# Regrouped start-up semaphore declarations and named operand lists in two matmul helpers of the fused conditioning and MoE kernel

A Trainium2 kernel in raw Bass, reviewed for correctness before it was run.

## The reference

~~~python
import numpy as np
import jax
import jax.numpy as jnp
def _softmax(x, axis=-1):
    return jax.nn.softmax(x, axis=axis)
def _gelu(x):
    return jax.nn.gelu(x, approximate=True)
def _silu(x):
    return jax.nn.silu(x)
def _sigmoid(x):
    return jax.nn.sigmoid(x)
def _layernorm(x, axis=-1, eps=1e-05):
    m = jnp.mean(x, axis=axis, keepdims=True)
    v = jnp.var(x, axis=axis, keepdims=True)
    return (x - m) / jnp.sqrt(v + eps)
def _scatter_add(tgt, idx, src, axis=0):
    return tgt.at[idx].add(src)
def _segment_sum(src, seg, n):
    return jax.ops.segment_sum(src, seg, n)
kernel_name = 'mk_adaln_ffn_d1_seqx_r8_f6dec9'
def setup_inputs(seed: int=0):
    np.random.seed(seed)
    _w = jnp.asarray
    def _rec_inputs():
        import jax
        import jax.numpy as jnp
        _rk = jax.random.key(seed)
        x = -8.015e-05 + 0.9999 * jax.random.normal(jax.random.fold_in(_rk, 1), (128, 32, 256), jnp.float32)
        _lenS = 32 - jax.random.randint(jax.random.fold_in(_rk, 7), (128,), 0, max(1, 32 // 4) + 1, jnp.int32)
        _lenS2 = 32 - jax.random.randint(jax.random.fold_in(_rk, 8), (128,), 0, max(1, 32 // 4) + 1, jnp.int32)
        cond_1024 = 0.00191187 + 0.999416 * jax.random.normal(jax.random.fold_in(_rk, 11), (128, 128), jnp.float32)
        return (x, cond_1024)
    x, cond_1024 = _rec_inputs()
    def _L0_cond_setup():
        import jax, jax.numpy as jnp
        import numpy as np
        B, N, V_DIM, Q_DIM = (32, 100, 256, 128)
        key = jax.random.key(seed)
        k1, k2, k3, k4 = jax.random.split(key, 4)
        v = jax.random.normal(k1, (B, N, V_DIM), dtype=jnp.float32)
        q = jax.random.normal(k2, (B, Q_DIM), dtype=jnp.float32)
        W3 = jax.random.normal(k3, (Q_DIM, V_DIM), dtype=jnp.float32) * (1.0 / np.sqrt(Q_DIM))
        b3 = jnp.zeros((V_DIM,), dtype=jnp.float32)
        W2 = jax.random.normal(k4, (V_DIM, V_DIM), dtype=jnp.float32) * (1.0 / np.sqrt(V_DIM))
        b2 = jnp.zeros((V_DIM,), dtype=jnp.float32)
        return {'v': v, 'q': q, 'W3': W3, 'b3': b3, 'W2': W2, 'b2': b2}
    _L0_cond_all = _L0_cond_setup()
    _L0_cond_in = {k: v for k, v in _L0_cond_all.items() if k in ('W3', 'b3', 'W2', 'b2')}
    del _L0_cond_all
    def _L0_ffn_setup():
        import jax, jax.numpy as jnp
        import numpy as np
        B, S, H, I, E, F, K, R, TOPK = (1, 128, 256, 176, 64, 8, 8, 8, 6)
        ISH = 2 * I
        def _fused_linear(x, W, qa, qb, scale, w):
            out = x @ W.T
            a = jnp.einsum('th,krh->tkr', x, qa)
            b = jnp.einsum('tkr,khr->tkh', a, qb)
            mix = jnp.einsum('tkh,tk->th', b, w)
            return out + scale[None, :] * mix
        def _moe_forward(hidden_states, gate_weight, inv_mapping, mask_up_W, gate_W, gate_qa, gate_qb, gate_scale, up_W, up_qa, up_qb, up_scale, down_W, down_qa, down_qb, down_scale, sh_gate_W, sh_up_W, sh_down_W):
            b, s, h = hidden_states.shape
            x = hidden_states.reshape(-1, h)
            T = x.shape[0]
            scores = jax.nn.softmax(x @ gate_weight.T, axis=-1)
            topk_w, topk_idx = jax.lax.top_k(scores, TOPK)
            w_dense = jnp.zeros((T, E), x.dtype).at[jnp.arange(T)[:, None], topk_idx].add(topk_w)
            flat = w_dense[:, inv_mapping]
            scalar = flat.sum(-1)
            soft = jax.nn.softmax(jnp.where(flat == 0, -1000000000.0, flat), axis=-1)
            def expert(muW, gW, gqa, gqb, gs, uW, uqa, uqb, us, dW, dqa, dqb, ds, w):
                xe = x + w @ muW.T
                gate = jax.nn.silu(_fused_linear(xe, gW, gqa, gqb, gs, w))
                up = _fused_linear(xe, uW, uqa, uqb, us, w)
                return _fused_linear(gate * up, dW, dqa, dqb, ds, w)
            outs = jax.vmap(expert, in_axes=(0,) * 13 + (1,))(mask_up_W, gate_W, gate_qa, gate_qb, gate_scale, up_W, up_qa, up_qb, up_scale, down_W, down_qa, down_qb, down_scale, soft)
            y = jnp.einsum('fth,tf->th', outs, scalar).reshape(b, s, h)
            sh = jax.nn.silu(hidden_states @ sh_gate_W.T) * (hidden_states @ sh_up_W.T) @ sh_down_W.T
            return y + sh
        key = jax.random.key(seed)
        ks = jax.random.split(key, 20)
        g = lambda k, shape, s=0.02: jax.random.normal(k, shape, jnp.float32) * s
        return {'hidden_states': jax.random.normal(ks[0], (B, S, H), jnp.float32), 'gate_weight': g(ks[1], (E, H)), 'inv_mapping': jnp.arange(E, dtype=jnp.int32).reshape(F, K), 'mask_up_W': g(ks[2], (F, H, K)), 'gate_W': g(ks[3], (F, I, H)), 'gate_qa': g(ks[4], (F, K, R, H)), 'gate_qb': g(ks[5], (F, K, I, R)), 'gate_scale': jnp.full((F, I), 0.1, jnp.float32), 'up_W': g(ks[6], (F, I, H)), 'up_qa': g(ks[7], (F, K, R, H)), 'up_qb': g(ks[8], (F, K, I, R)), 'up_scale': jnp.full((F, I), 0.1, jnp.float32), 'down_W': g(ks[9], (F, H, I)), 'down_qa': g(ks[10], (F, K, R, I)), 'down_qb': g(ks[11], (F, K, H, R)), 'down_scale': jnp.full((F, H), 0.1, jnp.float32), 'sh_gate_W': g(ks[12], (ISH, H)), 'sh_up_W': g(ks[13], (ISH, H)), 'sh_down_W': g(ks[14], (H, ISH))}
    _L0_ffn_all = _L0_ffn_setup()
    _L0_ffn_in = {k: v for k, v in _L0_ffn_all.items() if k in ('gate_weight', 'inv_mapping', 'mask_up_W', 'gate_W', 'gate_qa', 'gate_qb', 'gate_scale', 'up_W', 'up_qa', 'up_qb', 'up_scale', 'down_W', 'down_qa', 'down_qb', 'down_scale', 'sh_gate_W', 'sh_up_W', 'sh_down_W')}
    del _L0_ffn_all
    return {'x': x, 'cond_1024': cond_1024, 'L0_cond_W3': _L0_cond_in['W3'], 'L0_cond_b3': _L0_cond_in['b3'], 'L0_cond_W2': _L0_cond_in['W2'], 'L0_cond_b2': _L0_cond_in['b2'], 'L0_ffn_gate_weight': _L0_ffn_in['gate_weight'], 'L0_ffn_inv_mapping': _L0_ffn_in['inv_mapping'], 'L0_ffn_mask_up_W': _L0_ffn_in['mask_up_W'], 'L0_ffn_gate_W': _L0_ffn_in['gate_W'], 'L0_ffn_gate_qa': _L0_ffn_in['gate_qa'], 'L0_ffn_gate_qb': _L0_ffn_in['gate_qb'], 'L0_ffn_gate_scale': _L0_ffn_in['gate_scale'], 'L0_ffn_up_W': _L0_ffn_in['up_W'], 'L0_ffn_up_qa': _L0_ffn_in['up_qa'], 'L0_ffn_up_qb': _L0_ffn_in['up_qb'], 'L0_ffn_up_scale': _L0_ffn_in['up_scale'], 'L0_ffn_down_W': _L0_ffn_in['down_W'], 'L0_ffn_down_qa': _L0_ffn_in['down_qa'], 'L0_ffn_down_qb': _L0_ffn_in['down_qb'], 'L0_ffn_down_scale': _L0_ffn_in['down_scale'], 'L0_ffn_sh_gate_W': _L0_ffn_in['sh_gate_W'], 'L0_ffn_sh_up_W': _L0_ffn_in['sh_up_W'], 'L0_ffn_sh_down_W': _L0_ffn_in['sh_down_W']}
def reference(x, cond_1024, L0_cond_W3, L0_cond_b3, L0_cond_W2, L0_cond_b2, L0_ffn_gate_weight, L0_ffn_inv_mapping, L0_ffn_mask_up_W, L0_ffn_gate_W, L0_ffn_gate_qa, L0_ffn_gate_qb, L0_ffn_gate_scale, L0_ffn_up_W, L0_ffn_up_qa, L0_ffn_up_qb, L0_ffn_up_scale, L0_ffn_down_W, L0_ffn_down_qa, L0_ffn_down_qb, L0_ffn_down_scale, L0_ffn_sh_gate_W, L0_ffn_sh_up_W, L0_ffn_sh_down_W):
    import jax
    import jax.numpy as jnp
    def _L0_cond_ref(v, q, W3, b3, W2, b2):
        import jax, jax.numpy as jnp
        import numpy as np
        B, N, V_DIM, Q_DIM = (32, 100, 256, 128)
        q_emb = jax.nn.relu(q @ W3 + b3)
        n = v.shape[1]
        v_sum = jnp.sum(v, axis=1, keepdims=True)
        x = (n * v + v_sum) * q_emb[:, None, :]
        return jax.nn.relu(x @ W2 + b2)
    def _L0_ffn_ref(hidden_states, gate_weight, inv_mapping, mask_up_W, gate_W, gate_qa, gate_qb, gate_scale, up_W, up_qa, up_qb, up_scale, down_W, down_qa, down_qb, down_scale, sh_gate_W, sh_up_W, sh_down_W):
        import jax, jax.numpy as jnp
        import numpy as np
        B, S, H, I, E, F, K, R, TOPK = (1, 128, 256, 176, 64, 8, 8, 8, 6)
        ISH = 2 * I
        def _fused_linear(x, W, qa, qb, scale, w):
            out = x @ W.T
            a = jnp.einsum('th,krh->tkr', x, qa)
            b = jnp.einsum('tkr,khr->tkh', a, qb)
            mix = jnp.einsum('tkh,tk->th', b, w)
            return out + scale[None, :] * mix
        def _moe_forward(hidden_states, gate_weight, inv_mapping, mask_up_W, gate_W, gate_qa, gate_qb, gate_scale, up_W, up_qa, up_qb, up_scale, down_W, down_qa, down_qb, down_scale, sh_gate_W, sh_up_W, sh_down_W):
            b, s, h = hidden_states.shape
            x = hidden_states.reshape(-1, h)
            T = x.shape[0]
            scores = jax.nn.softmax(x @ gate_weight.T, axis=-1)
            topk_w, topk_idx = jax.lax.top_k(scores, TOPK)
            w_dense = jnp.zeros((T, E), x.dtype).at[jnp.arange(T)[:, None], topk_idx].add(topk_w)
            flat = w_dense[:, inv_mapping]
            scalar = flat.sum(-1)
            soft = jax.nn.softmax(jnp.where(flat == 0, -1000000000.0, flat), axis=-1)
            def expert(muW, gW, gqa, gqb, gs, uW, uqa, uqb, us, dW, dqa, dqb, ds, w):
                xe = x + w @ muW.T
                gate = jax.nn.silu(_fused_linear(xe, gW, gqa, gqb, gs, w))
                up = _fused_linear(xe, uW, uqa, uqb, us, w)
                return _fused_linear(gate * up, dW, dqa, dqb, ds, w)
            outs = jax.vmap(expert, in_axes=(0,) * 13 + (1,))(mask_up_W, gate_W, gate_qa, gate_qb, gate_scale, up_W, up_qa, up_qb, up_scale, down_W, down_qa, down_qb, down_scale, soft)
            y = jnp.einsum('fth,tf->th', outs, scalar).reshape(b, s, h)
            sh = jax.nn.silu(hidden_states @ sh_gate_W.T) * (hidden_states @ sh_up_W.T) @ sh_down_W.T
            return y + sh
        return _moe_forward(hidden_states, gate_weight, inv_mapping, mask_up_W, gate_W, gate_qa, gate_qb, gate_scale, up_W, up_qa, up_qb, up_scale, down_W, down_qa, down_qb, down_scale, sh_gate_W, sh_up_W, sh_down_W)
    x = x + _L0_ffn_ref(_L0_cond_ref(x, cond_1024, L0_cond_W3, L0_cond_b3, L0_cond_W2, L0_cond_b2), L0_ffn_gate_weight, L0_ffn_inv_mapping, L0_ffn_mask_up_W, L0_ffn_gate_W, L0_ffn_gate_qa, L0_ffn_gate_qb, L0_ffn_gate_scale, L0_ffn_up_W, L0_ffn_up_qa, L0_ffn_up_qb, L0_ffn_up_scale, L0_ffn_down_W, L0_ffn_down_qa, L0_ffn_down_qb, L0_ffn_down_scale, L0_ffn_sh_gate_W, L0_ffn_sh_up_W, L0_ffn_sh_down_W)
    return x
_drawn_inputs = setup_inputs
def setup_inputs(seed=0):
    import zlib
    import numpy as np
    out = dict(_drawn_inputs(seed))
    spreads = {'L0_cond_b3': (0.0, 0.1),
     'L0_cond_b2': (0.0, 0.8),
     'L0_ffn_gate_scale': (0.10000000149011612, 0.6),
     'L0_ffn_up_scale': (0.10000000149011612, 0.6),
     'L0_ffn_down_scale': (0.10000000149011612, 0.6)}
    factors = {'L0_ffn_mask_up_W': 64.0,
     'L0_ffn_gate_qa': 8.0,
     'L0_ffn_gate_qb': 8.0,
     'L0_ffn_up_qa': 8.0,
     'L0_ffn_up_qb': 8.0,
     'L0_ffn_down_qa': 8.0,
     'L0_ffn_down_qb': 8.0}
    for name, (base, spread) in spreads.items():
        noise = np.random.default_rng([zlib.crc32(name.encode()), seed]).standard_normal(out[name].shape)
        drawn = base * np.exp(spread * noise) if base else spread * noise
        out[name] = jnp.asarray(drawn.astype(out[name].dtype))
    for name, factor in factors.items():
        out[name] = (out[name] * factor).astype(out[name].dtype)
    return out
~~~

## The kernel before

This version passed the check below.

Parts that the change does not touch are left out, as marked.

~~~python
from contextlib import ExitStack, nullcontext
import concourse.bass as bass
from concourse import mybir
F32 = mybir.dt.float32
F32R = mybir.dt.float32r
I32 = mybir.dt.int32
ALU = mybir.AluOpType
ACT = mybir.ActivationFunctionType
AX = mybir.AxisListType.X
P = 128
BATCH, SEQ, H, COND = 128, 32, 256, 128
TOKENS = BATCH * SEQ
CH = 512
NCH = TOKENS // CH
CB = CH // SEQ
TT = CH // P
KH = H // P
E, F, K, R, TOPK = 64, 8, 8, 8, 6
KR = K * R
I = 176
TAIL = I - P
CW = KR + TAIL
ISH = 2 * I
SB = [(0, ISH - 2 * P), (ISH - 2 * P, P), (ISH - P, P)]
ROUTER = slice(P - E // 2, P)
assert SB[0][1] == ROUTER.start
XA, XGA, XC, XUB, XW = 0, P, 2 * P, 2 * P + CW, 3 * P + CW
QB = KH * XW
QGA, QGC, QUC, QUB = QB, QB + P, QB + P + CW, QB + P + 2 * CW
QW = 2 * P + 2 * CW
DN = QB + QW
SPLIT = DN + 2 * H
PIECES = NCH - 2
PW = -(-SPLIT // (2 * PIECES)) * 2
SPLITW = PW * PIECES
ADR = SPLITW
MU = ADR + 2 * KR
RAWW = MU + KH * P
SGW = 3 * 2 * P
BW2, BSG, BSD = 0, KH * H, KH * H + KH * SGW
BOOT = BSD + 3 * H
CONSTS = P + 3
NEG = -1.0e9
GONE = -3.0e38
ABSENT = 3.0e38
# ... lines 46 to 61 left out
def build(nc, xT, condT, W3, vecs, consts, inv, boot, raw_d, scale_d, outT):
    soft_d = nc.dram_tensor("soft_scratch", (NCH * (E + F), CH), F32, kind="Internal").ap()
    packed_d = nc.dram_tensor("packed_scratch", (NCH * 3 * E, CH), F32, kind="Internal").ap()
    with ExitStack() as ctx:
        def sb(name, cols, dt=F32):
            return ctx.enter_context(nc.sbuf_tensor(name, [P, cols], dt))
# ... lines 68 to 81 left out
        scb = sb("scales", QW + H)
        q = sb("q_emb", KH * BATCH)[:, :].rearrange("p (k b) -> p k b", k=KH)
        cst = sb("consts", CONSTS)
        eye, lomask, rowno = cst[:, 0:P], cst[:, P:P + 1], cst[:, P + 1:P + 3]
        onehot = sb("onehot", 2 * E)
        vec = sb("vectors", 2 * KH)
        seed = sb("table_seed", 2)
        b3s, b2s = vec[:, 0:KH], vec[:, KH:2 * KH]
        tail2 = sb("tail_hi_lo", CH, F32R)
        RA = sb("arena_r", 16 * CH + 2 * SPLITW, F32R)
        FA = sb("arena_f", 13 * CH)
        used = 2 * KH * CH + CH + 5 * TT * E + TT * (E + F) + TT * E + 2 * CH + TT * 8 + 2 * TT + 2 * TT * F + KH * CB
        LEFT = 13 * CH - used - CH
        (W2s, SGs, SDs, xcs, hSs, sfs) = carve(
            RA, [2 * KH * H, 2 * KH * SGW, 2 * 3 * H, 2 * KH * CH, 3 * 2 * CH, 2 * CH])
        W2s = W2s.rearrange("p (s k m) -> p s k m", s=2, k=KH)
        SGs = SGs.rearrange("p (s k m) -> p s k m", s=2, k=KH)
        SDs = SDs.rearrange("p (s b m) -> p s b m", s=2, b=3)
        xcs = xcs.rearrange("p (s k t) -> p s k t", s=2, k=KH)
        hSs = hSs.rearrange("p (b s t) -> p b s t", b=3, s=2)
        sfs = sfs.rearrange("p (s t) -> p s t", s=2)
        (xc_, hf_, RLs, lg, ex, rep, wsel, z, st, wTs, sS, mS, top, sm, rs, gm, gs, vs, _, sTs) = carve(
            FA, [KH * CH, KH * CH, CH, TT * E, TT * E, TT * E, TT * E, TT * E, TT * (E + F), TT * E, CH, CH,
                 TT * 8, TT, TT, TT * F, TT * F, KH * CB, LEFT, CH])
        xc = xc_.rearrange("p (k t) -> p k t", k=KH)
        hf = hf_.rearrange("p (k t) -> p k t", k=KH)
        lg, ex, rep, wsel, z, st, top = (v.rearrange("p (j e) -> p j e", j=TT)
                                         for v in (lg, ex, rep, wsel, z, st, top))
        W3s, cTs, invs = sS[:, 0:H], sS[:, H:H + BATCH], z[:, 0, :].bitcast(I32)
        invf, invn = ex[:, 0, :], ex[:, 1, :]
        SDraw = FA[:, used:used + 3 * H]
        r2 = carve(RA, [CH] * 16 + [2 * SPLITW])
        Vg, Vu, Xg, Xu, Ahi, Alo, Rhi, Rlo = (r2[2 * n:2 * n + 2] for n in range(8))
        Wt = [W_even[:, :].rearrange("p (s m) -> p s m", s=2), r2[16].rearrange("p (s m) -> p s m", s=2)]
        f2 = carve(FA, [CH] * 13)
        wexp, wdn, scl = (f2[2 * n:2 * n + 2] for n in range(3))
        ap, sA, sC, mA, mC, adc, adp = f2[6:13]
        PS = ctx.enter_context(nc.psum_tensor("ps", [P, 8, CH], F32))
        pC, pA, pB, pG, pad, pa = (PS[:, n, :] for n in range(6))
        pY = PS[:, 6:8, :]
        APK = slice(P - 32, P - 32 + 3 * K)
        TAILS = slice(KR, CW)
        def sem(name):
            return ctx.enter_context(nc.semaphore(name))
        def sems(names):
            return [sem(n) for n in names.split()]
        def pairs(names):
            return [[sem(n + "_even"), sem(n + "_odd")] for n in names.split()]
        (q_in, consts_in, x_in, w2_in, sg_in, sd_in, raw_in, soft_out, y_out) = sems(
            "q_in consts_in x_in w2_in sg_in sd_in raw_in soft_out y_out")
        (inv_f, inv_n, inv_w, inv_c, onehot_ok, q_mm, q_ok, boot_hi, w2_lo, boot_lo, xc_hi0, h_hi0, hf0_ok, seed_ok) = sems(
            "inv_f inv_n inv_w inv_c onehot_ok q_mm q_ok boot_hi w2_lo boot_lo xc_hi0 h_hi0 hf0_ok seed_ok")
        (vsum_ok, xsum_ok, xc0_ok, xc_ok, xc_hi, xc_lo, h_mm, hf_ok, h_hi, h_lo, rl_zero, rl_cp, tl_mm, lg_ok) = sems(
            "vsum_ok xsum_ok xc0_ok xc_ok xc_hi xc_lo h_mm hf_ok h_hi h_lo rl_zero rl_cp tl_mm lg_ok")
        (top_ok, absent_ok, rep_ok, dl_ok, ex_ok, sm_ok, rs_ok, wsel_ok, wn_ok, wT_mm, wT_cp, fl_mm) = sems(
            "top_ok absent_ok rep_ok dl_ok ex_ok sm_ok rs_ok wsel_ok wn_ok wT_mm wT_cp fl_mm")
        (z_neg, z_all, tot_ok, gm_ok, z_sub, z_exp, gs_ok, gr_ok, soft_ok, sT_mm, sT_cp, s_hi, s_lo) = sems(
            "z_neg z_all tot_ok gm_ok z_sub z_exp gs_ok gr_ok soft_ok sT_mm sT_cp s_hi s_lo")
        (sg_mm, s_sil, s_mul, s_ahi, s_alo, sy_mm, sy_add) = sems("sg_mm s_sil s_mul s_ahi s_alo sy_mm sy_add")
        a_mm, gA_mm, gB_mm, gC_mm, ad_mm, y_mm = pairs("a_mm gA_mm gB_mm gC_mm ad_mm y_mm")
        ap_ok, vg_lo, vu_lo, ad_sum, adp_ok, ad_lo, mulA, loA, mulC, loC, y_add = pairs(
            "ap_ok vg_lo vu_lo ad_sum adp_ok ad_lo mulA loA mulC loC y_add")
        vg_hi, vu_hi, xg_hi, xu_hi, ad_cp, silA, ad_hi, hiA, silC, hiC, thiC, tloC = pairs(
            "vg_hi vu_hi xg_hi xu_hi ad_cp silA ad_hi hiA silC hiC thiC tloC")
        scA, scC, wexp_in, wdn_in, scl_in, pk_in, pka_in = pairs("scA scC wexp_in wdn_in scl_in pk_in pka_in")
        (foldQ, foldR, piece_hi, piece_lo, adw_hi, adw_lo, g_mm, g_hi, a3_ok, g3g_ok, g3u_ok, zeros_ok) = sems(
            "foldQ foldR piece_hi piece_lo adw_hi adw_lo g_mm g_hi a3_ok g3g_ok g3u_ok zeros_ok")
        def f32(v):
            return v.bitcast(F32)
        def when(eng, t, steps_, cond):
            return eng.If(cond) if t in steps_ else nullcontext()
        def real(e):
            if isinstance(e, int):
                return e
            return nc.s_assert_within(e, 0, F - 1, skip_runtime_bounds_check_because="left out in the last pair")
        def chunks(eng, body):
            body(0, True, False)
            with eng.Fori(1, NCH - 1) as c:
                body(c, False, False)
            body(NCH - 1, False, True)
        block = ctx.enter_context(nc.Block())
        @block.sync
        def _(sp):
            sp.dma_start(y[:, :, 0:CH], xT[:, :, 0:CH]).then_inc(x_in, 16)
            sp.dma_start(W3s, W3).then_inc(q_in, 16)
            sp.dma_start(raw[:, BW2:BSG], boot[:, BW2:BSG]).then_inc(w2_in, 16)
            sp.dma_start(raw[:, BSG:BSD], boot[:, BSG:BSD]).then_inc(sg_in, 16)
            sp.dma_start(SDraw, boot[:, BSD:BOOT]).then_inc(sd_in, 16)
            def load_x(c):
                sp.wait_ge(x_in, c * 16)
                sp.dma_start(y[:, :, bass.ds(c * CH, CH)], xT[:, :, bass.ds(c * CH, CH)]).then_inc(x_in, 16)
            load_x(1)
            load_x(2)
            def load_split(e):
                e = real(e)
                sp.dma_start(raw[:, 0:SPLITW], raw_d[bass.ds(e * P, P), 0:SPLITW]).then_inc(raw_in, 16)
            def load_rest(e):
                e = real(e)
                sp.dma_start(raw[:, ADR:RAWW], raw_d[bass.ds(e * P, P), ADR:RAWW]).then_inc(raw_in, 16)
                row = scale_d[bass.ds(e, 1), :]
                sp.dma_start(scb[:, :], bass.AP(row.tensor, row.offset, [[0, P], [1, QW + H]])).then_inc(raw_in, 16)
            sp.wait_ge(boot_hi, 3)
            sp.wait_ge(w2_lo, 1)
            sp.wait_ge(boot_lo, 2)
            load_split(0)
            load_rest(0)
# ... lines 188 to 226 left out
                sp.dma_start(scl[n.p], bass.AP(total.tensor, total.offset, [[0, P], [1, CH]])
                             ).then_inc(scl_in[n.p], 16)
                sp.wait_ge(adp_ok[n.p], n.same)
                sp.dma_start(wdn[n.p][0:KR, :], bass.AP(row.tensor, row.offset, [[0, R], [CH, K], [1, CH]])
                             ).then_inc(wdn_in[n.p], 16)
            for prev, cur, nxt, (t, _j), more in steps(sp):
                if prev is None:
                    sp.wait_ge(soft_out, 64 * (NCH - 2))
                    sp.wait_ge(sg_mm, 3 * NCH)
                    sp.wait_ge(wn_ok, NCH)
                    sp.wait_ge(zeros_ok, 2)
                    load_unit(cur)
                    load_unit(nxt)
                    store(NCH - 2)
                    store(NCH - 1)
                    continue
                with when(sp, t, (15, 16), more):
                    load_unit(nxt)
                if t == 2:
                    sp.wait_ge(soft_out, 64 * NCH)
                if t in (7, 15):
                    with sp.If(more):
                        next_split(cur.e + 2)
                if t in (8, 16):
                    with sp.If(more):
                        next_rest(cur.e + 1)
            with sp.Fori(0, NCH // 2) as c:
                for p in (0, 1):
                    sp.wait_ge(y_add[p], c + ((F - 1) * NCH // 2 + 1))
                    sp.dma_start(outT[:, :, bass.ds((c * 2 + p) * CH, CH)], y[:, :, bass.ds((c * 2 + p) * CH, CH)]
                                 ).then_inc(y_out, 16)
            sp.wait_ge(y_out, 16 * NCH)
        @block.tensor
        def _(pe):
            def product(out, parts, first=True, last=True):
                for n, (lhsT, rhs) in enumerate(parts):
                    mm = pe.matmul(out, lhsT, rhs, start=first and n == 0, stop=last and n == len(parts) - 1)
                return mm
            def three(w_hi, w_lo, v_hi, v_lo):
                return [(w_hi, v_hi), (w_lo, v_hi), (w_hi, v_lo)]
            pe.wait_ge(q_in, 16 * 3)
            for m in range(KH):
                mm = product(PS[:, 2, m * BATCH:(m + 1) * BATCH], [(W3s[:, m * P:(m + 1) * P], cTs)])
            mm.then_inc(q_mm, 1)
            def h_products(c):
                pe.wait_ge(xc_hi, c + 1)
                pe.wait_ge(xc_lo, c + 1)
                pe.wait_ge(hf_ok, c)
                for m in range(KH):
                    ms = slice(m * P, (m + 1) * P)
                    product(PS[:, m, :], [x for k in range(KH) for x in
                                               three(W2s[:, 0, k, ms], W2s[:, 1, k, ms], xcs[:, 0, k, :], xcs[:, 1, k, :])]).then_inc(h_mm, 1)
            def h_of(c):
                return [[hs[:, s, k, bass.ds(c * CH, CH)] for k in range(KH)] for s in (0, 1)]
            pe.wait_ge(boot_hi, 1)
            pe.wait_ge(w2_lo, 1)
            h_products(0)
            pe.wait_ge(consts_in, 16 * 2)
            pe.wait_ge(onehot_ok, 1)
            pe.wait_ge(boot_hi, 3)
            pe.wait_ge(boot_lo, 2)
            def shared_up(c, b):
                hh, hl = h_of(c)
                pe.wait_ge(s_mul, c * 3 + b)
                if b == 1:
                    pe.wait_ge(rl_cp, c + 1)
                for g in (0, 1):
                    ms = slice((2 * b + g) * P, (2 * b + g + 1) * P)
                    mm = product(PS[:, 4 + g, :], [x for k in range(KH) for x in
                                                     three(SGs[:, 0, k, ms], SGs[:, 1, k, ms], hh[k], hl[k])])
                mm.then_inc(sg_mm, 1)
            def shared_down(c, b):
                n = SB[b][1]
                pe.wait_ge(s_ahi, c * 3 + b + 1)
                pe.wait_ge(s_alo, c * 3 + b + 1)
                if b == 0:
                    pe.wait_ge(sy_add, c)
                for m in range(KH):
                    ms = slice(m * P, (m + 1) * P)
                    mm = product(PS[:, 6 + m, :], three(SDs[0:n, 0, b, ms], SDs[0:n, 1, b, ms],
                                                        hSs[0:n, b, 0, :], hSs[0:n, b, 1, :]),
                                 first=b == 0, last=b == 2)
                mm.then_inc(sy_mm, 1)
            def gather(c):
                pe.wait_ge(wT_cp, c + 1)
                for j in range(TT // 2):
                    mm = product(PS[:, 3, (TT // 2 + j) * P:(TT // 2 + j + 1) * P],
                                 [(wTs[:, j * P:(j + 1) * P], onehot[:, :])])
                mm.then_inc(fl_mm, 1)
            def groups_to_rows(c):
                pe.wait_ge(soft_ok, c + 1)
                pe.wait_ge(tot_ok, c + 1)
                pe.wait_ge(sT_cp, c)
                for j in range(TT):
                    mm = pe.transpose(PS[0:E + F, 2, j * P:(j + 1) * P], st[:, j, :], eye)
                mm.then_inc(sT_mm, 1)
            def g_products(e, bank):
                pe.wait_ge(raw_in, e * 48 + 48)
                pe.wait_ge(a3_ok, e)
                pe.wait_ge(g3g_ok, e)
                pe.wait_ge(g3u_ok, e)
                product(bank[:, 0:XW], [(raw[:, MU + k * P:MU + (k + 1) * P], raw[:, k * XW:(k + 1) * XW])
                                        for k in range(KH)]).then_inc(g_mm, 1)
            def phase1(c, first, last):
                pe.wait_ge(h_hi, c + 1)
                pe.wait_ge(h_lo, c + 1)
                shared_up(c, 0)
                if not first:
                    gather(c - 1)
                    shared_down(c - 1, 2)
# ... lines 337 to 339 left out
                for j in range(TT):
                    mm = pe.transpose(PS[:, 3, j * P:(j + 1) * P], RLs[:, j * P:(j + 1) * P], eye)
                mm.then_inc(tl_mm, 1)
                shared_up(c, 1)
                if last:
# ... lines 345 to 349 left out
                shared_down(c, 0)
                if not first and not last:
                    groups_to_rows(c - 1)
                shared_down(c, 1)
# ... lines 354 to 357 left out
                for j in range(TT // 2):
                    mm = pe.transpose(PS[:, 3, j * P:(j + 1) * P], wsel[:, 2 * j:2 * j + 2, :], eye)
                mm.then_inc(wT_mm, 1)
            chunks(pe, phase1)
            def w(n, s, at, width=P, rows=slice(0, P)):
                return Wt[n.w][rows, s, at:at + width]
            def from_h(n, at, width=P):
                hh, hl = h_of(n.c)
                return [x for k in range(KH) for x in
                        three(w(n, 0, k * XW + at, width), w(n, 1, k * XW + at, width), hh[k], hl[k])]
            def adapters_in(n, fresh):
                if fresh:
# ... lines 370 to 372 left out
                pe.wait_ge(ap_ok[1 - n.p], n.last)
                product(pa, from_h(n, XA), last=False)
                pe.wait_ge(pka_in[n.p], n.same * 16 + 16)
                product(pa, [(A3[APK, n.w, :], Xg[n.p][APK, :])], first=False).then_inc(a_mm[n.p], 1)
            def down_adapter(n, fresh):
                if fresh:
                    pe.wait_ge(adw_hi, n.e + 1)
                    pe.wait_ge(adw_lo, n.e + 1)
                pe.wait_ge(hiA[n.p], n.now)
                pe.wait_ge(loA[n.p], n.now)
                pe.wait_ge(thiC[n.p], n.now)
                pe.wait_ge(tloC[n.p], n.now)
                pe.wait_ge(ad_sum[1 - n.p], n.last)
                product(pad, [(ADt[0:CW, n.w, 1, :], tail2[0:CW, :]),
                              (ADt[:, n.w, 0, :], Ahi[n.p]), (ADt[:, n.w, 0, :], Alo[n.p])]).then_inc(ad_mm[n.p], 1)
            def gate_up(n, fresh, starting=False):
                packed = slice(0, KR + 3 * K)
                if fresh:
                    pe.wait_ge(g3g_ok, n.e + 1)
                    pe.wait_ge(g3u_ok, n.e + 1)
                pe.wait_ge(mulC[1 - n.p], n.last)
                product(pC[0:CW, :], from_h(n, XC, CW), last=False)
                pe.wait_ge(vg_hi[n.p], n.now)
                pe.wait_ge(vg_lo[n.p], n.now)
                pe.wait_ge(xg_hi[n.p], n.now)
                pe.wait_ge(vu_hi[n.p], n.now)
                pe.wait_ge(vu_lo[n.p], n.now)
                pe.wait_ge(xu_hi[n.p], n.now)
                pe.wait_ge(pk_in[n.p], n.same * 32 + 32)
                up = slice(KR, P)
                product(pC[0:CW, :], [
                    (w(n, 0, QGC, CW), Vg[n.p]), (w(n, 1, QGC, CW, packed), Xg[n.p][packed, :]),
                    (w(n, 0, QUC, CW), Vu[n.p]), (w(n, 1, QUC, CW, up), Xu[n.p][up, :])],
                    first=False).then_inc(gC_mm[n.p], 1)
                if starting:
                    groups_to_rows(NCH - 1)
                pe.wait_ge(silA[1 - n.p], n.last)
                product(pA, from_h(n, XGA) + [(w(n, 0, QGA), Vg[n.p]), (w(n, 1, QGA, P, packed), Xg[n.p][packed, :])]
                        ).then_inc(gA_mm[n.p], 1)
                if starting:
                    pe.wait_ge(sT_cp, NCH)
                pe.wait_ge(mulA[1 - n.p], n.last)
                product(pB, from_h(n, XUB) + [(w(n, 0, QUB), Vu[n.p]), (w(n, 1, QUB), Xu[n.p])]
                        ).then_inc(gB_mm[n.p], 1)
            def down(n):
                pe.wait_ge(y_add[1 - n.p], n.last)
                for m in range(KH):
                    dA = DN + m * P
                    product(pY[:, m, :], three(w(n, 0, dA), w(n, 1, dA), Ahi[n.p], Alo[n.p]), last=False)
                pe.wait_ge(hiC[n.p], n.now)
                pe.wait_ge(loC[n.p], n.now)
                pe.wait_ge(ad_hi[n.p], n.now)
                pe.wait_ge(ad_lo[n.p], n.now)
                r = slice(0, CW)
                for m in range(KH):
                    dR = DN + H + m * P
                    mm = product(pY[:, m, :], three(w(n, 0, dR, P, r), w(n, 1, dR, P, r), Rhi[n.p][r, :], Rlo[n.p][r, :]),
                                 first=False)
                mm.then_inc(y_mm[n.p], 1)
            for prev, cur, nxt, (t, _j), more in steps(pe):
                if prev is None:
                    pe.wait_ge(s_mul, 3 * NCH)
                    adapters_in(cur, True)
                    gather(NCH - 1)
                    shared_down(NCH - 1, 2)
                    adapters_in(nxt, False)
                    gate_up(cur, True, starting=True)
                    pe.wait_ge(z_all, NCH)
                    pe.wait_ge(tot_ok, NCH)
                    g_products(1, pG)
                    continue
                with when(pe, t, (15, 16), more):
                    adapters_in(nxt, t in (7, 15))
                down_adapter(prev, t in (1, 9))
                with when(pe, t, (16,), more):
                    gate_up(cur, t in (8, 16))
                down(prev)
                if t in (8, 16):
                    with pe.If(more):
                        g_products(cur.e + 1, pG)
        @block.scalar
        def _(act):
            def copy(out, in_):
                return act.activation(out, in_, ACT.Copy)
            def load_silu():
                act.wait_ge(seed_ok, 1)
                act.activation(seed[:, 1:2], seed[:, 0:1], ACT.Silu)
            act.dma_start(cTs, condT).then_inc(q_in, 16)
            act.dma_start(vec[:, :], vecs).then_inc(q_in, 16)
            act.dma_start(cst[:, :], consts).then_inc(consts_in, 16)
            act.dma_start(invs, bass.AP(inv.tensor, 0, [[0, P], [1, E]])).then_inc(consts_in, 16)
            load_silu()
            act.wait_ge(q_in, 16 * 3)
            act.wait_ge(q_mm, 1)
            for m in range(KH):
                last = act.activation(q[:, m, :], PS[:, 2, m * BATCH:(m + 1) * BATCH], ACT.Relu, bias=b3s[:, m:m + 1])
            last.then_inc(q_ok, 1)
            act.wait_ge(w2_in, 16)
            copy(W2s[:, 0].rearrange("p k m -> p (k m)"), raw[:, BW2:BSG]).then_inc(boot_hi, 1)
            def condition_high(c):
                act.wait_ge(xc0_ok, c + 1)
                act.wait_ge(xc_ok, c + 1)
                act.wait_ge(h_mm, c * KH)
                copy(xcs[:, 0], xc).then_inc(xc_hi, 1)
            def h_high(c):
                act.wait_ge(h_hi, c)
                act.wait_ge(h_lo, c)
                for m in range(KH):
                    act.wait_ge(h_mm, c * KH + m + 1)
                    last = act.activation(hf[:, m, :], PS[:, m, :], ACT.Relu, bias=b2s[:, m:m + 1])
                last.then_inc(hf_ok, 1)
                act.wait_ge(hf_ok, c + 1)
                copy(hs[:, 0, :, bass.ds(c * CH, CH)], hf).then_inc(h_hi, 1)
            act.wait_ge(xc0_ok, 1)
            copy(xcs[:, 0, 0], xc[:, 0]).then_inc(xc_hi0, 1)
            act.wait_ge(xc_ok, 1)
            copy(xcs[:, 0, 1], xc[:, 1]).then_inc(xc_hi, 1)
            act.wait_ge(sg_in, 16)
            copy(SGs[:, 0].rearrange("p k m -> p (k m)"), raw[:, BSG:BSD]).then_inc(boot_hi, 1)
            act.wait_ge(sd_in, 16)
            copy(SDs[:, 0].rearrange("p b m -> p (b m)"), SDraw).then_inc(boot_hi, 1)
            for m in range(KH):
                act.wait_ge(h_mm, m + 1)
                act.activation(hf[:, m, :], PS[:, m, :], ACT.Relu, bias=b2s[:, m:m + 1]
                               ).then_inc((hf0_ok, hf_ok)[m], 1)
                act.wait_ge((hf0_ok, hf_ok)[m], 1)
                copy(hs[:, 0, m, 0:CH], hf[:, m, :]).then_inc((h_hi0, h_hi)[m], 1)
            act.wait_ge(boot_hi, 3)
            act.wait_ge(boot_lo, 2)
            def shared_silu(c, b):
                n = SB[b][1]
                act.wait_ge(sg_mm, c * 3 + b + 1)
                act.wait_ge(s_mul, c * 3 + b)
                act.activation(sS[0:n, :], PS[0:n, 4, :], ACT.Silu).then_inc(s_sil, 1)
            def shared_high(c, b, first):
                n = SB[b][1]
                act.wait_ge(s_mul, c * 3 + b + 1)
                if not first:
                    act.wait_ge(sy_mm, c * 3 + b - 2)
                copy(hSs[0:n, b, 0, :], mS[0:n, :]).then_inc(s_ahi, 1)
            def routed_rows(c):
                act.wait_ge(wT_mm, c + 1)
                act.wait_ge(fl_mm, c)
                copy(wTs, PS[:, 3, 0:TT * E]).then_inc(wT_cp, 1)
            def groups_exp(c):
                act.wait_ge(z_sub, c + 1)
                act.activation(z, z, ACT.Exp).then_inc(z_exp, 1)
            def group_rows(c):
                act.wait_ge(sT_mm, c + 1)
                act.wait_ge(soft_out, c * 64)
                act.wait_ge(s_lo, c)
                copy(sTs[0:E + F, :], PS[0:E + F, 2, :]).then_inc(sT_cp, 1)
            def group_rows_high(c):
                act.wait_ge(sT_cp, c + 1)
                copy(sfs[0:E, 0, :], sTs[0:E, :]).then_inc(s_hi, 1)
            def g_high(e, bank=pG):
# ... lines 529 to 532 left out
                copy(Gh[:, :], bank[:, 0:XW]).then_inc(g_hi, 1)
            def phase1(c, first, last):
                if not first:
                    routed_rows(c - 1)
                shared_silu(c, 0)
                act.wait_ge(tl_mm, c)
                act.wait_ge(rl_zero, 1)
                copy(RLs[0:E // 2, :], PS[ROUTER, 4, :])
                copy(RLs[E // 2:E, :], PS[ROUTER, 5, :]).then_inc(rl_cp, 1)
                if not last:
                    condition_high(c + 1)
                shared_high(c, 0, first)
                shared_silu(c, 1)
                if last:
                    g_high(0, pA)
                act.wait_ge(dl_ok, c + 1)
                act.activation(ex, ex, ACT.Exp).then_inc(ex_ok, 1)
                if not first:
                    groups_exp(c - 1)
                shared_high(c, 1, first)
                if not last:
                    h_high(c + 1)
                shared_silu(c, 2)
                if not first:
                    group_rows(c - 1)
                shared_high(c, 2, first)
                if not first:
                    group_rows_high(c - 1)
            chunks(act, phase1)
# ... lines 562 to 576 left out
            for prev, cur, nxt, (t, _j), more in steps(act):
# ... lines 578 to 588 left out
                else:
# ... lines 590 to 595 left out
                    act.wait_ge(y_mm[prev.p], prev.same)
                    copy(Rhi[prev.p][0:KR, :], adp[0:KR, :]).then_inc(ad_hi[prev.p], 1)
                    with when(act, t, (16,), more):
                        tail_silu(cur)
                with when(act, t, (15, 16), more):
                    adapters_high_again(nxt)
                with when(act, t, (16,), more):
# ... lines 603 to 606 left out
                    act.wait_ge(y_mm[cur.p], cur.same)
                    copy(Rhi[cur.p][TAILS, :], mC[TAILS, :]).then_inc(hiC[cur.p], 1)
                    act.wait_ge(ad_mm[1 - cur.p], cur.last)
                    copy(tail2[0:TAIL, :], mC[TAILS, :]).then_inc(thiC[cur.p], 1)
                    act.wait_ge(mulA[cur.p], cur.now)
                    copy(Ahi[cur.p], mA).then_inc(hiA[cur.p], 1)
                    act.wait_ge(loC[cur.p], cur.now)
                    copy(tail2[TAILS, :], f32(Rlo[cur.p][TAILS, :])).then_inc(tloC[cur.p], 1)
                if prev is None:
                    g_high(1)
# ... lines 617 to 620 left out
        def _(dve):
# ... lines 622 to 637 left out
            def condition_q(c, k, ok):
                dve.wait_ge(xsum_ok, c + 1)
                dve.wait_ge(q_ok, 1)
                v = xc[:, k, :].rearrange("p (b s) -> p b s", s=SEQ)
                qc = q[:, k, bass.ds(c * CB, CB)].unsqueeze(2).broadcast_to([P, CB, SEQ])
# ... lines 643 to 645 left out
            condition_q(0, 0, xc0_ok)
            dve.wait_ge(xc_hi0, 1)
            dve.tensor_tensor(xcs[:, 1, 0], xc[:, 0], f32(xcs[:, 0, 0]), sub)
            dve.wait_ge(xc_hi, 1)
            dve.tensor_tensor(xcs[:, 1, 1], xc[:, 1], f32(xcs[:, 0, 1]), sub).then_inc(xc_lo, 1)
            dve.wait_ge(consts_in, 16 * 2)
            dve.tensor_copy(invf, invs).then_inc(inv_f, 1)
            dve.wait_ge(inv_f, 1)
            dve.tensor_scalar(invn, invf, 0.0, float(E), ALU.is_lt, ALU.mult).then_inc(inv_n, 1)
            dve.wait_ge(inv_n, 1)
            dve.tensor_tensor(invf, invf, invn, ALU.add).then_inc(inv_w, 1)
            dve.wait_ge(inv_w, 1)
            dve.tensor_scalar(invf, invf, 0.0, float(E - 1), ALU.max, ALU.min).then_inc(inv_c, 1)
            dve.wait_ge(inv_c, 1)
            for n in (0, 1):
                last = dve.tensor_scalar(onehot[:, n * E:(n + 1) * E], invf, rowno[:, n:n + 1], None, ALU.is_equal)
            last.then_inc(onehot_ok, 1)
            dve.wait_ge(h_hi0, 1)
            dve.tensor_tensor(hs[:, 1, 0, 0:CH], hf[:, 0], f32(hs[:, 0, 0, 0:CH]), sub)
            dve.wait_ge(h_hi, 1)
            dve.tensor_tensor(hs[:, 1, 1, 0:CH], hf[:, 1], f32(hs[:, 0, 1, 0:CH]), sub).then_inc(h_lo, 1)
            def shared_mul(c, b):
# ... lines 668 to 670 left out
                dve.wait_ge(s_alo, c * 3 + b)
                dve.tensor_tensor(mS[0:n, :], PS[0:n, 5, :], sS[0:n, :], ALU.mult).then_inc(s_mul, 1)
            def by_group(v):
                return v.rearrange("p j (f k) -> p (j f) k", k=K)
            def groups_masked(c):
                flat = PS[:, 3, TT * E:2 * TT * E].rearrange("p (j e) -> p j e", j=TT)
                dve.wait_ge(fl_mm, c + 1)
                dve.wait_ge(soft_ok, c)
# ... lines 679 to 700 left out
            def shared_add(c):
                yc = y[:, :, bass.ds(c * CH, CH)]
                dve.wait_ge(sy_mm, c * 3 + 3)
                dve.tensor_tensor(yc, yc, pY, ALU.add).then_inc(sy_add, 1)
            def g_rows(rows, e, out, cols, ok, bank):
                dve.wait_ge(g_hi, e + 1)
# ... lines 707 to 711 left out
            def g_gate_up(e, wp, bank=pG):
                dve.wait_ge(piece_lo, e * PIECES + PIECES)
                g_rows(high, e, Wt[wp][:, 1, QGA:QGA + P + CW], slice(XGA, XGA + P + CW), g3g_ok, bank)
                g_rows(low, e, Wt[wp][:, 1, QUB:QUB + P], slice(XUB, XUB + P), g3u_ok, bank)
            def phase1(c, first, last):
                if not last:
                    condition_sums(c + 1)
                if not first:
                    shared_mul(c - 1, 2)
                if not last:
                    condition_xsum(c + 1)
                    condition_q(c + 1, 0, xc0_ok)
                if not first:
                    groups_masked(c - 1)
                shared_mul(c, 0)
                dve.wait_ge(tl_mm, c + 1)
                dve.wait_ge(dl_ok, c)
                dve.wait_ge(rep_ok, c)
                dve.tensor_copy(lg, PS[:, 3, :].rearrange("p (j s) -> p j s", j=TT)[:, :, 0:E]).then_inc(lg_ok, 1)
                dve.wait_ge(lg_ok, c + 1)
                if not first:
                    groups_less_max(c - 1)
                for j in range(TT):
# ... lines 735 to 745 left out
                shared_mul(c, 1)
                if not first:
                    shared_add(c - 1)
                dve.wait_ge(ex_ok, c + 1)
# ... lines 750 to 757 left out
                dve.tensor_tensor(wsel, wsel, rs.unsqueeze(2).broadcast_to([P, TT, E]), ALU.mult).then_inc(wn_ok, 1)
                if not first:
                    groups_normalised(c - 1)
                if last:
# ... lines 762 to 782 left out
            def add_y(n):
                yc = y[:, :, bass.ds(n.c * CH, CH)]
                dve.wait_ge(y_mm[n.p], n.now)
                dve.wait_ge(y_add[1 - n.p], n.last)
                dve.tensor_tensor(yc, yc, pY, ALU.add).then_inc(y_add[n.p], 1)
            for prev, cur, nxt, (t, _j), more in steps(dve):
                if prev is None:
# ... lines 790 to 799 left out
                if prev is not None:
# ... lines 801 to 808 left out
                    dve.wait_ge(ad_hi[n.p], n.now)
                    dve.tensor_tensor(Rlo[n.p][0:KR, :], adp[0:KR, :], f32(Rhi[n.p][0:KR, :]), sub
                                      ).then_inc(ad_lo[n.p], 1)
                with when(dve, t, (15, 16), more):
# ... lines 813 to 820 left out
                with when(dve, t, (16,), more):
# ... lines 822 to 828 left out
                    dve.wait_ge(y_mm[n.p], n.same)
                    dve.tensor_tensor(Rlo[n.p][TAILS, :], mC[TAILS, :], f32(Rhi[n.p][TAILS, :]), sub
                                      ).then_inc(loC[n.p], 1)
                    dve.wait_ge(scA[n.p], n.now)
# ... lines 833 to 847 left out
        def _(pool):
            sub = ALU.subtract
            pool.memset(seed[:, 0:1], 0.0).then_inc(seed_ok, 1)
            pool.memset(RLs, 0.0).then_inc(rl_zero, 1)
            def condition_q(c):
                pool.wait_ge(q_ok, 1)
                pool.wait_ge(xsum_ok, c + 1)
                v = xc[:, 1, :].rearrange("p (b s) -> p b s", s=SEQ)
                qc = q[:, 1, bass.ds(c * CB, CB)].unsqueeze(2).broadcast_to([P, CB, SEQ])
                pool.tensor_tensor(v, v, qc, ALU.mult).then_inc(xc_ok, 1)
            def condition_low(c):
                pool.wait_ge(xc_hi, c + 1)
                pool.tensor_tensor(xcs[:, 1], xc, f32(xcs[:, 0]), sub).then_inc(xc_lo, 1)
            def h_low(c):
                pool.wait_ge(h_hi, c + 1)
# ... lines 863 to 883 left out
            condition_q(0)
            pool.wait_ge(boot_hi, 1)
            pool.tensor_tensor(W2s[:, 1].rearrange("p k m -> p (k m)"), raw[:, BW2:BSG],
                               f32(W2s[:, 0].rearrange("p k m -> p (k m)")), sub).then_inc(w2_lo, 1)
            pool.wait_ge(boot_hi, 2)
            pool.tensor_tensor(SGs[:, 1].rearrange("p k m -> p (k m)"), raw[:, BSG:BSD],
                               f32(SGs[:, 0].rearrange("p k m -> p (k m)")), sub).then_inc(boot_lo, 1)
            pool.wait_ge(boot_hi, 3)
            pool.tensor_tensor(SDs[:, 1].rearrange("p b m -> p (b m)"), SDraw,
                               f32(SDs[:, 0].rearrange("p b m -> p (b m)")), sub).then_inc(boot_lo, 1)
            def shared_low(c, b):
                n = SB[b][1]
                pool.wait_ge(s_ahi, c * 3 + b + 1)
                pool.tensor_tensor(hSs[0:n, b, 1, :], mS[0:n, :], f32(hSs[0:n, b, 0, :]), sub).then_inc(s_alo, 1)
            def group_rows_low(c):
                pool.wait_ge(s_hi, c + 1)
                pool.wait_ge(soft_out, c * 64)
                pool.tensor_tensor(sfs[0:E, 1, :], sTs[0:E, :], f32(sfs[0:E, 0, :]), sub).then_inc(s_lo, 1)
            def phase1(c, first, last):
                if last:
                    adapter_weights(0, 0)
# ... lines 905 to 907 left out
                shared_low(c, 0)
                if not first and not last:
                    piece(0, 0, c - 1, None)
                shared_low(c, 1)
# ... lines 912 to 917 left out
                shared_low(c, 2)
                if first:
                    fold(0)
                else:
# ... lines 922 to 951 left out
def kernel(x, cond_1024, L0_cond_W3, L0_cond_b3, L0_cond_W2, L0_cond_b2, L0_ffn_gate_weight, L0_ffn_inv_mapping,
# ... lines 953 to 1028 left out
    arrays = {"in_" + n: np.ascontiguousarray(a) for n, a in arrays.items()}
    nc = bacc.Bacc("TRN2", target_bir_lowering=False, num_devices=1)
    args = [nc.dram_tensor(n, a.shape, mybir.dt.from_np(a.dtype), kind="ExternalInput").ap() for n, a in arrays.items()]
    out = nc.dram_tensor("out_T", (P, KH, TOKENS), F32, kind="ExternalOutput").ap()
# ... lines 1033 to 1036 left out
~~~

## The change

The edit tidies the raw-semaphore kernel without altering its schedule. The fourteen start-up semaphores are declared in two shorter groups, one for the inverse map, one-hot and query embedding, and one for the boot weights and the first chunk. In `h_products` and `down`, the long operand lists are bound to a local `parts` before being handed to `product`, so that each call is short. The instruction stream and every wait and increment are meant to stay as they were.

~~~diff
--- before.py
+++ after.py
@@ -128,10 +128,11 @@
         def pairs(names):
             return [[sem(n + "_even"), sem(n + "_odd")] for n in names.split()]
         (q_in, consts_in, x_in, w2_in, sg_in, sd_in, raw_in, soft_out, y_out) = sems(
             "q_in consts_in x_in w2_in sg_in sd_in raw_in soft_out y_out")
-        (inv_f, inv_n, inv_w, inv_c, onehot_ok, q_mm, q_ok, boot_hi, w2_lo, boot_lo, xc_hi0, h_hi0, hf0_ok, seed_ok) = sems(
-            "inv_f inv_n inv_w inv_c onehot_ok q_mm q_ok boot_hi w2_lo boot_lo xc_hi0 h_hi0 hf0_ok seed_ok")
+        (inv_f, inv_n, inv_w, inv_c, onehot_ok, q_mm, q_ok) = sems("inv_f inv_n inv_w inv_c onehot_ok q_mm q_ok")
+        (seed_ok, boot_hi, w2_lo, boot_lo, xc_hi0, hf0_ok, h_hi0) = sems(
+            "seed_ok boot_hi w2_lo boot_lo xc_hi0 hf0_ok h_hi0")
         (vsum_ok, xsum_ok, xc0_ok, xc_ok, xc_hi, xc_lo, h_mm, hf_ok, h_hi, h_lo, rl_zero, rl_cp, tl_mm, lg_ok) = sems(
             "vsum_ok xsum_ok xc0_ok xc_ok xc_hi xc_lo h_mm hf_ok h_hi h_lo rl_zero rl_cp tl_mm lg_ok")
         (top_ok, absent_ok, rep_ok, dl_ok, ex_ok, sm_ok, rs_ok, wsel_ok, wn_ok, wT_mm, wT_cp, fl_mm) = sems(
             "top_ok absent_ok rep_ok dl_ok ex_ok sm_ok rs_ok wsel_ok wn_ok wT_mm wT_cp fl_mm")
@@ -273,10 +274,11 @@
                 pe.wait_ge(xc_lo, c + 1)
                 pe.wait_ge(hf_ok, c)
                 for m in range(KH):
                     ms = slice(m * P, (m + 1) * P)
-                    product(PS[:, m, :], [x for k in range(KH) for x in
-                                               three(W2s[:, 0, k, ms], W2s[:, 1, k, ms], xcs[:, 0, k, :], xcs[:, 1, k, :])]).then_inc(h_mm, 1)
+                    parts = [x for k in range(KH) for x in
+                             three(W2s[:, 0, k, ms], W2s[:, 1, k, ms], xcs[:, 0, k, :], xcs[:, 1, k, :])]
+                    product(PS[:, m, :], parts).then_inc(h_mm, 1)
             def h_of(c):
                 return [[hs[:, s, k, bass.ds(c * CH, CH)] for k in range(KH)] for s in (0, 1)]
             pe.wait_ge(boot_hi, 1)
             pe.wait_ge(w2_lo, 1)
@@ -425,10 +427,10 @@
                 pe.wait_ge(ad_lo[n.p], n.now)
                 r = slice(0, CW)
                 for m in range(KH):
                     dR = DN + H + m * P
-                    mm = product(pY[:, m, :], three(w(n, 0, dR, P, r), w(n, 1, dR, P, r), Rhi[n.p][r, :], Rlo[n.p][r, :]),
-                                 first=False)
+                    parts = three(w(n, 0, dR, P, r), w(n, 1, dR, P, r), Rhi[n.p][r, :], Rlo[n.p][r, :])
+                    mm = product(pY[:, m, :], parts, first=False)
                 mm.then_inc(y_mm[n.p], 1)
             for prev, cur, nxt, (t, _j), more in steps(pe):
                 if prev is None:
                     pe.wait_ge(s_mul, 3 * NCH)
~~~

## The check

The check is the build for the chip, then a run in the instruction-level simulator with its race detector on. The run must end, and the outputs must be finite and agree with the reference within bounds. The ways it can end:

A. it passes
B. a data race: two accesses to the same memory (SBUF, PSUM or DRAM) that nothing orders, a PSUM bank conflict among them
C. a semaphore race: a wait that different increments can meet, or an increment or clear that is not ordered with a wait and can change what the wait sees
D. deadlock or hang: instructions wait on each other for ever, whether the build finds the cycle, the simulator stops, or the run times out
E. NaN or inf turns up in an output or on the way
F. wrong values: finite, but they differ from the reference by more than the check allows
G. a read of memory that was never written or still holds another tile's data, or an access out of bounds
H. the build refuses the kernel: no space, an operand or instruction that the hardware rules do not allow, or a check of the builder such as low-precision accumulation
I. the chip stops the program with an error

## The review, before the run

**Semaphore declarations.** The greatest risk is a name bound to the wrong semaphore, or an unpacking of the wrong length.
- The old statement unpacked 14 names from 14 words.
- The first new statement has 7 targets and 7 words: `inv_f inv_n inv_w inv_c onehot_ok q_mm q_ok`.
- The second has 7 targets and 7 words, in the same order on both sides: `seed_ok boot_hi w2_lo boot_lo xc_hi0 hf0_ok h_hi0`.
- `hf0_ok` and `h_hi0` have changed places, and `seed_ok` has moved to the front. Targets and string agree, so each variable still owns a semaphore of its own name.
- The union of the two groups is the old set of 14. No name is lost, and none appears in another group.
- All the visible groups together still give 153 semaphores, below the 256 of a NeuronCore, of which some are reserved. Only allocation order differs, and no visible line depends on a semaphore's number.

**Counts on the moved semaphores.**
- `boot_hi` gets three increments, all from ScalarE in program order (W2, SG, SD). Waits of 1, 2 and 3 therefore identify the copies uniquely.
- `w2_lo` gets one from GpSimd, and TensorE waits for 1.
- `boot_lo` gets two from GpSimd. The waits visible on it are for 2.
- `xc_hi0` is raised once after `copy(xcs[:, 0, 0], xc[:, 0])`, and VectorE waits for 1.
- `hf0_ok` and `h_hi0` are used only for m = 0 of chunk 0; ScalarE reaches them through `(hf0_ok, hf_ok)[m]` and `(h_hi0, h_hi)[m]`. They are picked by name, so declaration order does not matter. A swap here would be the likeliest slip, and it is absent.
- `seed_ok` is raised once by the GpSimd memset and waited for by `load_silu`.

**`h_products`.**
- `parts` is built inside the `m` loop after `ms` is set, so each m takes its own column slice.
- The list has KH × 3 = 6 pairs in the former order.
- `product(PS[:, m, :], parts)` keeps the default `first` and `last`. Start falls on pair 0 and stop on pair 5.
- `.then_inc(h_mm, 1)` still sits on the matmul that `product` returns, inside the loop. That gives two increments per chunk, matching `h_mm, c * KH + m + 1` and `h_mm, c * KH` on ScalarE.
- The waits on `xc_hi`, `xc_lo` and `hf_ok` still precede the loop, so banks 0 and 1 are not rewritten before the Relu has read them.

**`down`.**
- `parts` uses `dR` from the current m and `r = slice(0, CW)`, both set earlier.
- The call keeps `first=False`, so it continues the group opened with `last=False` on `Ahi`/`Alo` in the same bank of `pY`. The default `last=True` closes it.
- `mm.then_inc(y_mm[n.p], 1)` remains outside the loop, on the last matmul of m = 1. This is one increment per unit, as `add_y` expects with `n.now`.
- The four waits on `hiC`, `loC`, `ad_hi` and `ad_lo` still stand before the operands are used.

**Python scope.** `parts` is a local of each nested helper. `product` has a parameter of that name, which does not collide. `three`, `w` and `product` are all bound before the helpers run. The comprehension's `k` and `x` do not leak.

**Buffers, bounds, numerics.** No tile, slice, dtype, PSUM bank or accumulation order changes. The hi/lo split products are summed in the same order, so values should be identical. No read is added or moved earlier, so there is no new uninitialised read and no new unordered pair.

**Least trusted place.** The reordered second semaphore group deserves the least trust, since a mismatch between targets and string would be easy to miss. It was compared word by word and agrees. In any case a consistent relabelling would still be a distinct semaphore for each use.

The previous version passed, and the edit emits the same instructions with renumbered semaphores.

Chances: A 97%, B 0.6%, C 0.5%, D 0.5%, E 0.2%, F 0.4%, G 0.2%, H 0.5%, I 0.1%.

Forecast: A

## The result

The version passed the check.

## Which parts matter

Each of these was run through the same check:

- the change without its part at lines 132 to 133 (from `(inv_f, inv_n, inv_w, inv_c, onehot_ok, q_mm, q_ok, boot_hi, w2_lo, bo`) of the kernel before: passed the check
- the change without its part at lines 277 to 278 (from `product(PS[:, m, :], [x for k in range(KH) for x in`) of the kernel before: passed the check
- the change without its part at lines 429 to 430 (from `mm = product(pY[:, m, :], three(w(n, 0, dR, P, r), w(n, 1, dR, P, r), `) of the kernel before: passed the check

## Why

The edit has three parts: two names for operand lists, and one regrouping of semaphore declarations. The whole change passed. So did each version in which one part was put back as before, so no part is needed to make up for another.

**Declarations.** The old tuple had 14 targets. The new ones have 7, `inv_f` to `q_ok`, and 7, `seed_ok` to `h_hi0`. In each, the targets and the words of the string stand in the same order.
- `hf0_ok` and `h_hi0` change places on both sides, so each variable still holds its own semaphore.
- Only the order in which semaphores are created moves. The run with the old declarations kept and the run with the new ones both passed, so this change of order does not matter to the check.
- A lost word would have raised an unpacking error in Python. A word lost on both sides would have left a name undefined where it is used (not run).
- Two words swapped on one side only would have been a relabelling: each variable would still have a semaphore that nothing else raises (not run).

**`h_products`.** `parts` is made inside the loop over m, after `ms = slice(m * P, (m + 1) * P)`. It holds KH × 3 = 6 operand pairs per bank, in the old order.
- The increment stays inside the loop: `product(PS[:, m, :], parts).then_inc(h_mm, 1)`. That is 2 per chunk and 16 over 8 chunks.
- ScalarE depends on the two steps through `act.wait_ge(h_mm, m + 1)` in chunk 0 and `act.wait_ge(h_mm, c * KH + m + 1)` later.
- Had the increment moved out of the loop, chunk 0 would have raised `h_mm` only to 1. In code order, TensorE's holder is `pe.wait_ge(h_hi, c + 1)` with c = 0, at the head of its `phase1`. ScalarE's waiter is `act.wait_ge(h_mm, m + 1)` with m = 1, ahead of the Relu and the copy that raises `h_hi`. ScalarE would wait for a second increment that TensorE could give only in a later call of `h_products`, which it does not reach until ScalarE has gone on: a deadlock (not run).
- Had `ms` and `parts` both been set once before the loop, for one fixed m, both banks would have received one column slice, giving wrong values; with `parts` alone moved there, `ms` would not yet be bound and Python would have stopped (not run).

**`down`.** Each bank of `pY` is opened by the products of `Ahi` and `Alo` with `last=False`, and continued by `product(pY[:, m, :], parts, first=False)`.
- The `first=False` was in the call that was split, so it was the easiest thing to lose. Without it, the first matmul of the second call would carry `start`. The Trainium skill's page "PSUM — Partial Sum Buffer" says that such a matmul clears the written-bits of the bank and overwrites, so on the chip the partial sum would be lost: wrong values, and by that page no error (not run).
- The waits on `hiC`, `loC`, `ad_hi` and `ad_lo` still stand before the loop that uses `Rhi` and `Rlo`.
- `mm.then_inc(y_mm[n.p], 1)` stays after the loop, once per unit. There are F × NCH = 64 units, 32 per parity. This agrees with the last store's wait on `y_add`, 3 + 28 + 1 = 32.

**Not settled.** The definitions of `n.now`, `n.same`, `n.last` and `steps` are in lines left out. The edit does not touch them, and they rest on the earlier pass. No emitted instruction streams are shown; that they are identical apart from semaphore numbers is read from the source. No faulty variant was run.

## On a chip

No run on a chip is shown. The code declares 153 semaphores in its visible groups, below the 256 per core that the overview page of the Trainium skill gives, of which some are reserved. The skill's VectorE page warns of a trn2 deadlock under dense completion increments from several engines; this kernel uses many such increments, the edit adds none, and nothing shown tests it.

## The review in hindsight

The forecast of A was right. The deciding step was to compare targets and strings word by word, noting that "`hf0_ok` and `h_hi0` have changed places" on both sides. With it went the check that each helper kept its keyword and the place of its increment: "The call keeps `first=False`" and "remains outside the loop, on the last matmul of m = 1".

The remark that a consistent relabelling "would still be a distinct semaphore for each use" is sound, and explains why the reordering carried little risk even had the strings been shuffled. The count of 153 semaphores is correct for the visible groups.

The review named the second declaration group as the least trusted place. A lost `first=False` in `down`, or a moved `.then_inc(h_mm, 1)`, would have been a quieter fault than a word lost from a declaration, since neither need raise a Python error. The review checked both, so this is only a matter of ranking.

## What to carry to other kernels

When an edit only names an operand list or regroups declarations, compare three things with the old text: the order and number of targets against the strings, the keywords on the split call, and whether the increment stands inside or outside the loop. In an accumulation split over two calls, check the start flag of the second one first, because on the chip a start in mid-group loses the partial sum without an error. Here the run with the old declarations and the run with the regrouped ones both passed, so this change of creation order was harmless.
